# A change to a kernel

A Trainium2 kernel in raw Bass. Each change is traced through the code before it is run; then its result is given, and at the end why.

## The inputs

The reference program's inputs, by name, type and shape:

~~~text
x: float32 [50000, 64]
src: int32 [50000]
dst: int32 [50000]
edge_weight: float32 [50000]
edge_weight_n2: float32 [50000]
L0_gnn_W: float32 [64, 64]
L0_gnn_b: float32 [64]
L0_gnn_deg_coeff: float32 [2]
L0_gnn_coeff_param: float32 [3]
L0_gnn_scale_param: float32 [1]
L1_gnn_mW1: float32 [128, 128]
L1_gnn_mb1: float32 [128]
L1_gnn_mW2: float32 [128, 64]
L1_gnn_mb2: float32 [64]
L1_gnn_uW1: float32 [128, 128]
L1_gnn_ub1: float32 [128]
L1_gnn_uW2: float32 [128, 64]
L1_gnn_ub2: float32 [64]
~~~

## The kernel

This version passes the check below. Parts that the changes do not touch are left out, as marked.

~~~python
import concourse.bass as bass
from concourse import mybir
from contextlib import ExitStack
FP32 = mybir.dt.float32
INT32 = mybir.dt.int32
BF16 = mybir.dt.bfloat16
FP16 = mybir.dt.float16
ALU = mybir.AluOpType
ACT = mybir.ActivationFunctionType
AX = mybir.AxisListType
P = 128
N = 50000
E = 50000
D = 64
# ... lines 15 to 21 left out
G = 4
ESLOTS = 4
TILES = 392
GROUPS = TILES // G
# ... lines 26 to 37 left out
AHEADS = GROUPS // ESLOTS
# ... lines 39 to 43 left out
CHUNKS = -(-TILES // P)
# ... lines 45 to 50 left out
assert BLOCKS % SLOTS == 1 and SLOTS % 2 == 0 and GROUPS % 2 == 0 and TILES * P >= E and REST_E > 0
class Steps:
    def __init__(self, eng, sem, start=0):
        self.eng, self.sem, self.n, self.made = eng, sem, start, 0
    def mark(self, ins):
        self.n = self.n + 1
        self.made += 1
        ins.then_inc(self.sem, 1)
    def wait(self):
        self.eng.wait_ge(self.sem, self.n)
# ... lines 61 to 63 left out
class Semaphores:
# ... lines 65 to 69 left out
    def clear(self, sp):
        for sem in self.made:
            sp.sem_clear(sem)
    def give_back(self):
        self.ctx.close()
def began(k):
    return not isinstance(k, int) or k > 0
def count(s, k, back=0, slots=0):
    return (slots or SLOTS) * k + s + 1 - back
def has(s, k, back, slots=0):
    return not isinstance(k, int) or count(s, k, back, slots) > 0
def rows_of(tab, base, r=R):
    return tab[bass.ds(base, P * r), :].rearrange("(p r) d -> p (r d)", r=r)
def build(nc, x, src, dst, edge_weight, edge_weight_n2, W, b, deg_coeff, coeff_param, scale_param,
          mW1, mb1, mW2, mb2, uW1, ub1, uW2, ub2, out):
    ctx = ExitStack()
    with ctx:
# ... lines 87 to 90 left out
        tabs = {name: table(name, [ROWS, D]) for name in ("wh", "x1", "h1", "agg")}
        tabs["ends"] = table("ends", [2, TILES, P])
        tabs["rel"] = nc.dram_tensor("rel", [TILES, P], FP16, kind="Internal").ap()
        c = dict(
# ... lines 95 to 102 left out
            ident=sb("ident", [P, P]),
# ... lines 104 to 108 left out
            parity=sb("parity", [P, 2, GROUPS, G]),
            rel_int=sb("rel_int", [P, 2, GROUPS, G], INT32),
# ... lines 111 to 113 left out
            rel_col=sb("rel_col", [P, GROUPS, G]),
# ... lines 115 to 126 left out
            edge_f=sb("edge_f", [P, 3, GROUPS, G]),
            edge_i=sb("edge_i", [P, 2, GROUPS, G], INT32),
# ... lines 129 to 138 left out
def edge_places(nc, dve, c, done):
# ... lines 140 to 147 left out
    row_of = lambda i: c["ident"][0:3, i:i + 1]
# ... lines 149 to 155 left out
def prepare(nc, c, tabs, src, dst, edge_weight, edge_weight_n2, W, b, deg_coeff, coeff_param,
            scale_param, mW1, mb1, mW2, mb2, uW1, ub1, uW2, ub2):
    with ExitStack() as ctx:
        def sb(name, shape, dt=FP32):
            return ctx.enter_context(nc.sbuf_tensor(name, shape, dt))
        def sem(name):
            return c["sems"].new(name)
# ... lines 163 to 169 left out
        at = sb("at", [P, 2, CHUNKS])
# ... lines 171 to 175 left out
        TC = GROUPS * G
# ... lines 177 to 185 left out
        pads_made, rows_loaded, consts_loaded, mlps_loaded = (
            sem("pads_made"), sem("rows_loaded"), sem("consts_loaded"), sem("mlps_loaded"))
        pool_steps, pool_made, dve_steps = sem("pool_steps"), sem("pool_made"), sem("dve_steps")
        rows_ready, cols_done, soft_in, soft_exp, mix_in, mix_exp = (
            sem("rows_ready"), sem("cols_done"), sem("soft_in"), sem("soft_exp"), sem("mix_in"),
            sem("mix_exp"))
        stats_clear, first_ready, first_done = sem("stats_clear"), sem("first_ready"), sem("first_done")
        soft_log, cols_taken, ends_stored, blk_clear = (
            sem("soft_log"), sem("cols_taken"), sem("ends_stored"), sem("blk_clear"))
        rel_ready, rel_turned = sem("rel_ready"), sem("rel_turned")
        with nc.Block() as block:
# ... lines 197 to 222 left out
            def _(act):
# ... lines 224 to 236 left out
                for to, of in consts:
                    act.dma_start(to, of).then_inc(consts_loaded, 16)
                act.wait_ge(rows_loaded, 12 * 16)
                with nc.allow_non_contiguous_dma(reason="bias columns"):
                    for to, of in mlps:
                        act.dma_start(to, of).then_inc(mlps_loaded, 16)
# ... lines 243 to 250 left out
            def _(pool):
# ... lines 252 to 258 left out
                steps.mark(nc.gpsimd.memset(c["ident"][:], 0.0))
# ... lines 260 to 266 left out
                nc.gpsimd.affine_select(out=c["ident"][:], in_=c["ident"][:], compare_op=ALU.not_equal,
# ... lines 268 to 278 left out
            def _(pe):
                pe.wait_ge(pool_made, 8)
                pe.wait_ge(rows_ready, 1)
                for i in range(4):
                    for ch in range(CHUNKS):
                        q = P if ch < FULL else LAST_T
                        last = nc.tensor.transpose(c["bank"][i][:, ch * P:ch * P + q],
                                                   rows_f[0:q, i, ch, :], c["ident"][0:q, 0:q])
# ... lines 287 to 289 left out
                for ch in range(CHUNKS):
                    q = P if ch < FULL else LAST_T
                    nc.tensor.transpose(c["bank"][4][0:1, ch * P:ch * P + q], first[0:q, ch:ch + 1],
                                        c["ident"][0:q, 0:q])
                    nc.tensor.transpose(c["bank"][7][0:1, ch * P:ch * P + q], at[0:q, 0, ch:ch + 1],
                                        c["ident"][0:q, 0:q])
                nc.tensor.matmul(c["bank"][5][0:1, 0:CHUNKS], ones_col[:], short[:], start=True,
                                 stop=True).then_inc(first_done, 1)
                pe.wait_ge(rel_ready, 1)
                for ch in range(CHUNKS):
                    q = P if ch < FULL else LAST_T
                    last = nc.tensor.transpose(c["bank"][5][:, ch * P:ch * P + q], rel_f[0:q, ch, :],
                                               c["ident"][0:q, 0:q])
                last.then_inc(rel_turned, 1)
            @block.vector
            def _(dve):
# ... lines 306 to 315 left out
                for q, ch in ((P, slice(0, FULL)), (LAST_T, slice(FULL, CHUNKS))):
# ... lines 317 to 324 left out
                steps.link(nc.vector.tensor_scalar(at[:, 0, :], first_int[:, 1, :], float(LAST_AT), None, ALU.min))
                steps.link(nc.vector.tensor_scalar(at[:, 1, :], at[:, 0, :], 2.0, None, ALU.mult))
# ... lines 327 to 330 left out
                steps.link(nc.vector.tensor_reduce(shorts[:], c["bank"][5][0:1, 0:CHUNKS], AX.X, ALU.add))
                steps.mark(nc.vector.tensor_scalar(c["near"][:], shorts[:], 0.5, None, ALU.is_lt))
                for q, ch in [(P, i) for i in range(FULL)] + [(LAST_T, FULL)]:
                    steps.mark(nc.vector.tensor_scalar(rel_rows[0:q, ch, :], rows_f[0:q, 1, ch, :], first[0:q, ch:ch + 1], CLIP,
                                                       ALU.subtract, ALU.min))
                    steps.mark(nc.vector.tensor_scalar(rel_f[0:q, ch, :], rows_f[0:q, 1, ch, :], at[0:q, 1, ch:ch + 1], CLIP,
# ... lines 337 to 342 left out
                for i in range(2):
                    steps.mark(nc.vector.tensor_copy(flat(ef[:, i, 0:GROUPS, :]), c["bank"][i][:, 0:TC]))
                    steps.mark(nc.vector.tensor_copy(flat(c["edge_i"][:, i, 0:GROUPS, :]), c["bank"][i][:, 0:TC]))
                steps.mark(nc.vector.tensor_copy(adj[:], c["bank"][2][:, 0:TC]))
                dve.wait_ge(consts_loaded, 6 * 16)
                steps.mark(nc.vector.tensor_scalar(soft[0][:, 0:TC], c["bank"][3][:, 0:TC], dc[:, 0:1], dc[:, 1:2],
                                                   ALU.mult, ALU.add))
# ... lines 350 to 352 left out
                row_of = lambda i: c["ident"][0:3, i:i + 1]
# ... lines 354 to 362 left out
                steps.link(nc.vector.tensor_tensor(differ[:], flat(ef[:, 0, 0:GROUPS, :]),
                                                   flat(ef[:, 1, 0:GROUPS, :]), ALU.not_equal))
# ... lines 365 to 374 left out
                steps.mark(nc.vector.tensor_tensor(flat(ef[:, 2, 0:GROUPS, :]), adj[:], soft[1][:, 0:TC], ALU.mult))
                steps.link(nc.vector.tensor_scalar(c["mix"][:], cps[2][:], soft[1][:, TC:TC + 1], None, ALU.mult))
def rounds_of_blocks(eng, parts, slots=0, blocks=0):
    slots, blocks = slots or SLOTS, blocks or BLOCKS
# ... lines 379 to 381 left out
    def steps(k):
        for j in range(slots):
            for offset, part in parts:
                s, r = (j + offset) % slots, k + (j + offset) // slots
                if not isinstance(k, int) or 0 <= r * slots + s < blocks:
# ... lines 387 to 393 left out
def base_of(s, k):
    if isinstance(k, int) and k * SLOTS + s == BLOCKS - 1:
# ... lines 396 to 401 left out
class Slots:
# ... lines 403 to 406 left out
    def sem(self, name):
        return self.all.new(f"{self.tag}_{name}")
    def sems(self, name, n=SLOTS):
        return [self.sem(f"{name}{s}") for s in range(n)]
class LayerNorm:
    def __init__(self, nc, c, slots, h):
# ... lines 413 to 417 left out
        self.beside_ready = slots.sem("beside_ready")
        self.x_in = slots.sems("x_in")
        (self.total_ready, self.mean_ready, self.xc_ready, self.sq_ready, self.ssq_ready,
         self.std_ready, self.rstd_ready, self.h_ready) = (
            slots.sem(n) for n in ("total_ready", "mean_ready", "xc_ready", "sq_ready", "ssq_ready",
# ... lines 423 to 462 left out
    def dve_h_of(self, dve, s, k, to):
        dve.wait_ge(self.beside_ready, count(s, k))
        self.nc.vector.scalar_tensor_tensor(self.h[s][:, 0:to], rows(self.xc[s][:])[:, 0:to], 0.0,
                                            self.beside[s][:, 0:to].unsqueeze(2).to_broadcast([P, to, D]),
                                            ALU.max, ALU.mult).then_inc(self.h_ready, 1)
def node_phase0(nc, c, tabs, x, slots):
# ... lines 469 to 471 left out
    turned, hT_ready, wh_done, wh_ready, x1_ready = (
        slots.sem(n) for n in ("turned", "hT_ready", "wh_done", "wh_ready", "x1_ready"))
    ln.h_act_ready = slots.sem("h_act_ready")
    SPLIT = R // 2 + 1
    pads_stored = slots.sem("pads_stored")
# ... lines 477 to 481 left out
    def sync(sp):
        for name in ("wh", "x1", "h1"):
# ... lines 484 to 498 left out
    def vector(dve):
# ... lines 500 to 504 left out
        def normed(s, k):
            if began(k):
                dve.wait_ge(turned, count(s, k, SLOTS))
# ... lines 508 to 516 left out
    def gpsimd(pool):
        rows_ahead = [(g, j) for g in range(AHEADS) for j in range(G)]
        def gather_ahead(start, end):
            for g, j in rows_ahead[start:end]:
                pool.indirect_dma_start(
                    out=c["ahead"][:, g, j, :], out_offset=None, in_=x,
# ... lines 523 to 530 left out
    def scalar(act):
        def copy_hT(s, k):
            act.wait_ge(turned, count(s, k))
            if began(k):
                act.wait_ge(wh_done, count(s, k, SLOTS))
            nc.scalar.copy(hT[s][:], turn_bank[s % 2][:]).then_inc(hT_ready, 1)
        def copy_wh(s, k):
# ... lines 538 to 540 left out
            nc.scalar.copy(wh[s][:], wh_bank[s % 2][:]).then_inc(wh_ready, 1)
        def normed(s, k):
            if began(k):
                act.wait_ge(turned, count(s, k, SLOTS))
# ... lines 545 to 547 left out
    def tensor(pe):
        def turn(s, k):
# ... lines 550 to 553 left out
            for q in range(R // 2):
                last = nc.tensor.transpose(turn_bank[s % 2][:, q * P:(q + 1) * P],
                                           h[s][:, q * 2 * D:(q + 1) * 2 * D], c["ident"][:])
            last.then_inc(turned, 1)
# ... lines 558 to 569 left out
def first_phases(nc, c, tabs, x, sb):
    before, done = c["sems"], Semaphores(nc)
# ... lines 572 to 584 left out
    with ExitStack() as ctx:
        slots = Slots(nc, c, ctx, "n1")
# ... lines 587 to 589 left out
        agg_clear = slots.sem("agg_clear")
        ln.h_act_ready = slots.sem("h_act_ready")
# ... lines 592 to 594 left out
        def _(sp):
# ... lines 596 to 599 left out
            for s in range(ESLOTS):
                sp.wait_ge(edges.added[s], 16 * G * -(-(GROUPS - s) // ESLOTS))
            def store(s, k):
# ... lines 603 to 607 left out
                sp.dma_start(rows_of(tabs["h1"], base), h[s][:]).then_inc(stored[s], 16)
# ... lines 609 to 618 left out
            nc.vector.tensor_copy(c["bank"][MASK_BANK][:], c["not_before"][:]).then_inc(c["mask_ready"], 1)
# ... lines 620 to 631 left out
        def _(pool):
# ... lines 633 to 641 left out
            def clear(s, k):
                if isinstance(k, int) and k < 2:
# ... lines 644 to 661 left out
    before.give_back()
def edge_phase(nc, c, tabs):
    with ExitStack() as ctx:
        with ExitStack() as own:
            near = NearBuffers(c, Slots(nc, c, own, "e1"))
        far = EdgeBuffers(c, Slots(nc, c, ctx, "e1"), 1)
        with nc.Block() as block:
            @block.sync
            def _(sp):
                edge_sync(nc, sp, c, tabs, near, far, 1)
            @block.gpsimd
            def _(pool):
                edge_gpsimd(nc, pool, c, tabs, near, far, 1)
            @block.vector
            def _(dve):
                edge_vectors(nc, dve, c, near, far, 1)
            @block.scalar
            def _(act):
                edge_scalars(nc, act, c, near, far, 1)
            @block.tensor
            def _(pe):
                edge_tensors(nc, pe, c, near, far, 1)
def both_ways(c, eng, close, apart):
    is_near = eng.value_load(c["near"][0:1, 0:1], min_val=0, max_val=1)
    with eng.If(is_near > 0):
        close()
    with eng.Else():
        apart()
def edge_sync(nc, sp, c, tabs, near, far, layer):
    def apart():
        edge_loads(nc, sp, c, tabs, far, layer, False)
        if layer == 1:
            for s in range(ESLOTS):
                sp.wait_ge(far.added[s], 16 * G * -(-(GROUPS - s) // ESLOTS))
            def load_sums(s, k):
                if has(s, k, ESLOTS, ESLOTS):
                    sp.wait_ge(far.rows_turned, count(s, k, ESLOTS, ESLOTS))
                sp.dma_start(far.rows[s][:], tabs["agg"][bass.ds((ESLOTS * k + s) * 2 * P, 2 * P), :]
                             .rearrange("(p i) d -> p (i d)", i=2)).then_inc(far.rows_in[s], 16)
            rounds_of_blocks(sp, [(0, load_sums)], ESLOTS, TURNS)
    both_ways(c, sp, lambda: edge_loads(nc, sp, c, tabs, near, layer, True) if layer == 0 else near_sync(nc, sp, c, tabs, near),
              apart)
def edge_gpsimd(nc, pool, c, tabs, near, far, layer):
    both_ways(c, pool, lambda: edge_pool(nc, pool, c, tabs, near, layer, True) if layer == 0 else near_pool(nc, pool, c, tabs, near),
              lambda: edge_pool(nc, pool, c, tabs, far, layer, False))
def edge_vectors(nc, dve, c, near, far, layer):
    def apart():
        edge_vector(nc, dve, c, far, layer, False)
        def keep_turned(s, k):
            dve.wait_ge(far.rows_turned, count(s, k, 0, ESLOTS))
            nc.vector.tensor_copy(c["agg"][:, bass.ds((ESLOTS * k + s) * P, P)], c["bank"][s % 2][:, 0:P]
                                  ).then_inc(far.rows_kept, 1)
        if layer == 1:
            rounds_of_blocks(dve, [(0, keep_turned)], ESLOTS, TURNS)
    both_ways(c, dve, lambda: edge_vector(nc, dve, c, near, layer, True) if layer == 0 else near_vector(nc, dve, c, near), apart)
def edge_scalars(nc, act, c, near, far, layer):
    both_ways(c, act, lambda: edge_scalar(nc, act, c, near, layer, True) if layer == 0 else near_scalar(nc, act, c, near),
              lambda: edge_scalar(nc, act, c, far, layer, False))
def edge_tensors(nc, pe, c, near, far, layer):
    def apart():
        edge_tensor(nc, pe, c, far, layer, False)
        def turn_sums(s, k):
            pe.wait_ge(far.rows_in[s], 16 * (k + 1))
            if has(s, k, 2, ESLOTS):
                pe.wait_ge(far.rows_kept, count(s, k, 2, ESLOTS))
            nc.tensor.transpose(c["bank"][s % 2][:, 0:P], far.rows[s][:], c["ident"][:]).then_inc(far.rows_turned, 1)
        if layer == 1:
            rounds_of_blocks(pe, [(0, turn_sums)], ESLOTS, TURNS)
    both_ways(c, pe, lambda: edge_tensor(nc, pe, c, near, layer, True) if layer == 0 else near_tensor(nc, pe, c, near), apart)
class NearBuffers:
    def __init__(self, c, slots):
        def bufs(name, shape, n=ESLOTS, dt=FP32):
            return slots.bufs(f"near_{name}", shape, n, dt)
        self.rel = bufs("rel", [P, G * P], dt=FP16)
        self.window = bufs("window", [P, G, WK, D])
        self.ids = bufs("ids", [P, G], dt=INT32)
        self.source = bufs("source", [P, G, D])
        self.to_edge = bufs("to_edge", [P, WK, G * P], 2)
        self.to_node = bufs("to_node", [P, G, HALF], 2)
        self.endsT, self.hid = bufs("endsT", [P, G * P]), bufs("hid", [P, G * P], 2)
        self.msgs = bufs("msgs", [P, G, 2, D], 2)
        self.rel_in, self.window_in, self.source_in = (
            slots.sems(f"near_{n}", ESLOTS) for n in ("rel_in", "window_in", "source_in"))
        (self.ids_ready, self.to_edge_ready, self.to_node_ready, self.found, self.turned, self.endsT_ready, self.hid_done,
         self.hid_ready, self.mlp_done, self.msgs_ready, self.summed, self.agg_ready, self.waited) = (
            slots.sem(f"near_{n}") for n in ("ids_ready", "to_edge_ready", "to_node_ready", "found", "turned", "endsT_ready",
                                             "hid_done", "hid_ready", "mlp_done", "msgs_ready", "summed", "agg_ready", "waited"))
def near_sync(nc, sp, c, tabs, t):
    def load(s, k):
        if has(s, k, ESLOTS, ESLOTS):
            sp.wait_ge(t.to_edge_ready, WK * count(s, k, ESLOTS, ESLOTS))
        sp.dma_start(t.rel[s][:], tabs["rel"][bass.ds((ESLOTS * k + s) * G, G), :].rearrange("t e -> (t e)")
                     .partition_broadcast(P)).then_inc(t.rel_in[s], 16)
        _, firsts = nc.values_load_multi_w_load_instructions(
            c["first_i"][0:1, bass.ds((ESLOTS * k + s) * G, G)], engines=(mybir.EngineType.SP,), min_val=0,
            max_val=ROWS - WINDOW, skip_runtime_bounds_check_because=CLAMPED)
        if has(s, k, ESLOTS, ESLOTS):
            sp.wait_ge(t.found, count(s, k, ESLOTS, ESLOTS))
        for j in range(G):
            sp.dma_start(t.window[s][:, j].rearrange("p w d -> p (w d)"),
                         rows_of(tabs["h1"], firsts[j], WK)).then_inc(t.window_in[s], 16)
    rounds_of_blocks(sp, [(0, load)], ESLOTS, GROUPS)
def near_pool(nc, pool, c, tabs, t):
    def gather(s, k):
        pool.wait_ge(t.ids_ready, count(s, k, 0, ESLOTS))
        if has(s, k, ESLOTS, ESLOTS):
            pool.wait_ge(t.turned, count(s, k, ESLOTS, ESLOTS))
# ... lines 769 to 775 stand in the diff
    bank = c["bank"]
    def ids(s, k):
        if has(s, k, ESLOTS, ESLOTS):
            dve.wait_ge(t.source_in[s], 16 * G * k)
        nc.vector.tensor_copy(t.ids[s][:], c["edge_i"][:, 0, bass.ds(ESLOTS * k + s, 1), :].rearrange("p a j -> p (a j)")
                              ).then_inc(t.ids_ready, 1)
    def to_edge(s, k, w):
        if w == 0:
            dve.wait_ge(t.rel_in[s], 16 * (k + 1))
            if has(s, k, 2, ESLOTS):
                dve.wait_ge(t.found, count(s, k, 2, ESLOTS))
        nc.vector.tensor_scalar(t.to_edge[s % 2][:, w, :], t.rel[s][:], c["in_window"][:, w:w + 1], None,
                                ALU.is_equal).then_inc(t.to_edge_ready, 1)
    def to_node(s, k, pair):
        if pair == 0 and has(s, k, 2, ESLOTS):
            dve.wait_ge(t.summed, 2 * count(s, k, 2, ESLOTS))
        for j in (pair, pair + 1):
            nc.vector.tensor_scalar(t.to_node[s % 2][:, j], c["in_span"][:],
                                    c["rel_col"][:, bass.ds(ESLOTS * k + s, 1), j:j + 1].rearrange("p a j -> p (a j)"), None,
                                    ALU.is_equal).then_inc(t.to_node_ready, 1)
    def keep(s, k, odd):
        dve.wait_ge(t.mlp_done, count(s, k, 0, ESLOTS))
        if has(s, k, 2, ESLOTS):
            dve.wait_ge(t.summed, 2 * count(s, k, 2, ESLOTS))
        nc.vector.tensor_tensor(t.msgs[s % 2][:, :, odd, :], bank[3][:, 0:G * D].rearrange("p (j d) -> p j d", d=D),
                                c["parity"][:, odd, bass.ds(ESLOTS * k + s, 1), :].rearrange("p a j -> p (a j)")
                                .unsqueeze(2).to_broadcast([P, G, D]), ALU.mult).then_inc(t.msgs_ready, 1)
    places = {}
    def place(s, k):
        places[s] = nc.values_load_multi_w_load_instructions(
            c["at_i"][0:1, bass.ds((ESLOTS * k + s) * G, G)], engines=(mybir.EngineType.DVE,), min_val=0,
            max_val=LAST_AT, skip_runtime_bounds_check_because=CLAMPED)[1]
    def add(s, k, j):
        if j % 2 == 0:
            dve.wait_ge(t.summed, 2 * count(s, k, 1, ESLOTS) + j // 2 + 1)
        if j > 0 or has(s, k, 1, ESLOTS):
            dve.wait_ge(t.agg_ready, G * count(s, k, 1, ESLOTS) + j)
        here = c["agg"][:, bass.ds(places[s][j], HALF)]
        sums = bank[4 + 2 * (s % 2) + j // 2][:, j % 2 * HALF:(j % 2 + 1) * HALF]
        nc.vector.tensor_tensor(here, sums, here, ALU.add).then_inc(t.agg_ready, 1)
    def of(part, i):
        return lambda s, k: part(s, k, i)
    rounds_of_blocks(dve, [(-10, place), (-10, of(add, 0)), (-8, of(keep, 0)), (-10, of(add, 1)), (-8, of(keep, 1)),
                           (-10, of(add, 2)), (-8, of(to_node, 0)), (-10, of(add, 3)), (-8, of(to_node, 2)), (0, ids),
                           (-2, of(to_edge, 0)), (-2, of(to_edge, 1)), (-2, of(to_edge, 2))], ESLOTS, GROUPS)
def near_scalar(nc, act, c, t):
    bank = c["bank"]
    def copy_ends(s, k):
        act.wait_ge(t.turned, count(s, k, 0, ESLOTS))
# ... lines 825 to 831 stand in the diff
            act.wait_ge(t.mlp_done, count(s, k, 2, ESLOTS))
        nc.scalar.activation(t.hid[s % 2][:], bank[2][:], ACT.Relu, bias=c["mb1_col"][:, 0:1]).then_inc(t.hid_ready, 1)
    rounds_of_blocks(act, [(-6, relu), (-4, copy_ends)], ESLOTS, GROUPS)
def near_tensor(nc, pe, c, t):
    bank = c["bank"]
    def find(s, k):
# ... lines 838 to 844 stand in the diff
                    half = j % 2 * D
                    last = nc.tensor.matmul(bank[s % 2][half:half + D, j * P:(j + 1) * P], t.window[s][:, j, w, :],
                                            t.to_edge[s % 2][:, w, j * P:(j + 1) * P], start=w == 0, stop=w == WK - 1)
# ... lines 848 to 862 stand in the diff
        for half, weights in enumerate((c["mw1"], c["mw1_odd"])):
            last = nc.tensor.matmul(to[:, :, half, :], weights[:], ends[:, :, half, :], start=True, stop=True)
        last.then_inc(t.hid_done, 1)
    def message(s, k):
        pe.wait_ge(t.hid_ready, count(s, k, 0, ESLOTS))
        if has(s, k, 1, ESLOTS):
            pe.wait_ge(t.msgs_ready, 2 * count(s, k, 1, ESLOTS))
        nc.tensor.matmul(bank[3][:, 0:G * D].rearrange("p (j d) -> p j d", d=D), c["ones_rows"][:],
                         c["mb2_parts"][:].unsqueeze(1).to_broadcast([3, G, D]), start=True, stop=False)
        for j in range(G):
            last = nc.tensor.matmul(bank[3][:, j * D:(j + 1) * D], t.hid[s % 2][:, j * P:(j + 1) * P], c["mw2"][:],
                                    start=False, stop=j == G - 1)
        last.then_inc(t.mlp_done, 1)
    def sums(s, k):
        pe.wait_ge(t.to_node_ready, G * count(s, k, 0, ESLOTS))
        pe.wait_ge(t.msgs_ready, 2 * count(s, k, 0, ESLOTS))
        if has(s, k, 2, ESLOTS):
            pe.wait_ge(t.agg_ready, G * count(s, k, 2, ESLOTS))
        for j in range(G):
            to = bank[4 + 2 * (s % 2) + j // 2]
            last = nc.tensor.matmul(to[:, j % 2 * HALF:(j % 2 + 1) * HALF], t.msgs[s % 2][:, j].rearrange("p i d -> p (i d)"),
                                    t.to_node[s % 2][:, j, :], start=True, stop=True)
            if j % 2:
                last.then_inc(t.summed, 1)
    rounds_of_blocks(pe, [(-9, sums), (-3, find), (-3, turn), (-7, message), (-5, hidden)], ESLOTS, GROUPS)
class AheadBuffers:
    def __init__(self, c, slots):
        def buf(name, shape):
            return slots.bufs(f"ahead_{name}", shape, 1)[0]
        self.rows = c["ahead"]
        self.xc, self.sq, self.h, self.hT = (buf(n, [P, G * D]) for n in ("xc", "sq", "h", "hT"))
        self.total, self.mean, self.ssq, self.std, self.rstd = (
            buf(n, [P, G]) for n in ("total", "mean", "ssq", "std", "rstd"))
        (self.total_ready, self.mean_ready, self.xc_ready, self.sq_ready, self.ssq_ready, self.std_ready,
         self.rstd_ready, self.h_ready, self.turned, self.hT_ready, self.wh_done, self.copied) = (
            slots.sem(f"ahead_{n}") for n in ("total_ready", "mean_ready", "xc_ready", "sq_ready", "ssq_ready", "std_ready",
                                              "rstd_ready", "h_ready", "turned", "hT_ready", "wh_done", "copied"))
    def due(self, s, k, at):
        return s == at and (not isinstance(k, int) or k < AHEADS)
    def row(self, k):
        return self.rows[:, bass.ds(k, 1), :, :].rearrange("p g j d -> p (g j) d")
    def split(self, a):
        return a[:].rearrange("p (j d) -> p j d", d=D)
    def by_row(self, a):
        return a[:].unsqueeze(2).to_broadcast([P, G, D])
class EdgeBuffers:
    def __init__(self, c, slots, layer, early=False):
        def bufs(name, shape, dt=FP32):
            return slots.bufs(name, shape, ESLOTS, dt)
        self.src_at = layer
        self.dst_at = 1 - layer
        self.ids = bufs("ids", [P, 2, G], INT32)
        self.ef = bufs("ef", [P, 3, G])
        self.ends = bufs("ends", [P, G, 2, D])
        if layer == 0:
            self.ahead = AheadBuffers(c, slots)
        if not early:
            self.work_buffers(c, slots, layer)
    def work_buffers(self, c, slots, layer):
        def bufs(name, shape, dt=FP32):
            return slots.bufs(name, shape, ESLOTS, dt)
        self.owners = bufs("owners", [P, G * P])
        if layer == 0:
            self.rel = bufs("rel", [P, G * P], FP16)
            self.window = bufs("window", [P, G, WK, D])
            self.onehot = bufs("onehot", [P, WK, G * P])
        self.same = bufs("same", [P, G * (G + 1) // 2, P], BF16)
        self.later = bufs("later", [P, G])
        self.trashed = bufs("trashed", [P, 2, G])
        self.to = bufs("to", [P, G], INT32)
        self.sums, self.parts = bufs("sums", [P, G, D]), bufs("parts", [P, 3, G, D], BF16)
        if layer == 0:
            halves = [c["bank"][b][:].rearrange("p (h j d) -> p h j d", h=2, d=D) for b in FIND_BANKS]
            self.msgs, self.left = [a[:, 1] for a in halves], [a[:, 0] for a in halves]
        else:
            self.msgs, self.left = ([a[:] for a in bufs(n, [P, G, D])] for n in ("msgs", "left"))
        if layer == 0:
            self.prod, self.sq = bufs("prod", [P, G, D]), bufs("sq", [P, G, 2, D])
            self.dot, self.norm2, self.norm = bufs("dot", [P, G]), bufs("norm2", [P, G, 2]), bufs("norm", [P, G, 2])
            self.small = bufs("small", [P, 7, G])
        else:
            self.endsT, self.hid = bufs("endsT", [P, G * P]), bufs("hid", [P, G * P])
            self.rows, self.rows_in = bufs("rows", [P, P]), slots.sems("rows_in", ESLOTS)
            self.rows_turned, self.rows_kept = slots.sem("rows_turned"), slots.sem("rows_kept")
        self.numbers_in, self.window_in = (slots.sems(n, ESLOTS) for n in ("numbers_in", "window_in"))
        self.gathered, self.added = c["gathered"][layer], c["added"][layer]
        (self.onehot_ready, self.found, self.found_ready, self.same_ready, self.ids_ready, self.to_ready,
         self.msgs_ready, self.summed, self.sums_ready, self.steps, self.waited,
         self.ef_ready, self.apart_ready, self.away_ready, self.zeroed,
         self.high_ready, self.left_ready, self.mid_ready, self.low_ready) = (
            slots.sem(n) for n in ("onehot_ready", "found", "found_ready", "same_ready", "ids_ready", "to_ready",
                                   "msgs_ready", "summed", "sums_ready", "steps", "waited",
# ... lines 955 to 957 left out
        if layer == 0:
            self.norm2_ready, self.norm_ready = (
                slots.sem(n) for n in ("norm2_ready", "norm_ready"))
        else:
            self.turned, self.endsT_ready, self.hid_done, self.hid_ready, self.mlp_done = (
                slots.sem(n) for n in ("turned", "endsT_ready", "hid_done", "hid_ready", "mlp_done"))
        self.ends_used = self.msgs_ready if layer == 0 else self.turned
# ... lines 965 to 972 left out
    def all_gathered(self, eng, s, k, near):
        if self.is_ahead(s, near):
            eng.wait_ge(self.ahead.copied, k + 1)
# ... lines 976 to 979 left out
def edge_loads(nc, sp, c, tabs, t, layer, near):
    table = tabs["wh" if layer == 0 else "h1"]
    def numbers(s, k, end):
        return tabs["ends"][end, bass.ds((ESLOTS * k + s) * G, G), :].rearrange("t e -> (t e)").partition_broadcast(P)
    def load(s, k):
# ... lines 985 to 994 left out
        if has(s, k, ESLOTS, ESLOTS):
            sp.wait_ge(t.found, count(s, k, ESLOTS, ESLOTS))
# ... lines 997 to 1007 left out
    rounds_of_blocks(sp, [(0, load)] + [(0, clear)] * clears, ESLOTS, GROUPS)
    if clears:
        sp.wait_ge(t.zeroed, 16 * (1 + GROUPS))
def edge_pool(nc, pool, c, tabs, t, layer, near):
    gathered_tab, added_tab = (tabs["wh"], tabs["x1"]) if layer == 0 else (tabs["h1"], tabs["agg"])
    def gather_rows(s, k, j):
# ... lines 1014 to 1018 left out
        for end, at in ((0, t.src_at), (1, t.dst_at))[:1 if near else 2]:
            pool.indirect_dma_start(
                out=t.ends[s][:, j, at, :], out_offset=None, in_=gathered_tab,
                in_offset=bass.IndirectOffsetOnAxis(ap=t.ids[s][:, end, j:j + 1], axis=0),
            ).then_inc(t.gathered[s], 16)
    def gather(s, k):
        if layer == 0 and near:
            last = isinstance(k, int) and k * ESLOTS + s == GROUPS - 1
# ... lines 1027 to 1032 left out
    def scatter(s, k):
# ... lines 1034 to 1040 left out
        for j in range(G):
            pool.indirect_dma_start(
                out=added_tab, out_offset=bass.IndirectOffsetOnAxis(ap=t.to[s][:, j:j + 1], axis=0),
                in_=t.sums[s][:, j, :], in_offset=None, compute_op=ALU.add).then_inc(t.added[s], 16)
    rounds_of_blocks(pool, [(0, gather), (-3, scatter)], ESLOTS, GROUPS)
    for s in range(ESLOTS):
        pool.wait_ge(t.added[s], 16 * G * -(-(GROUPS - s) // ESLOTS))
def edge_vector(nc, dve, c, t, layer, near):
# ... lines 1049 to 1055 left out
    def lookup(s, k):
        t.numbers(dve, s, k, near)
        if has(s, k, ESLOTS, ESLOTS):
            dve.wait_ge(t.found, count(s, k, ESLOTS, ESLOTS))
# ... lines 1060 to 1092 left out
    def weigh(s, k):
# ... lines 1094 to 1104 left out
        nc.vector.scalar_tensor_tensor(t.msgs[s], t.end_rows(c, s, slice(0, G), 1, near), 1.0, a[:, 0, :].unsqueeze(2).to_broadcast([P, G, D]),
                                       ALU.mult, ALU.mult).then_inc(t.msgs_ready, 1)
        assert steps.made == weigh_steps
    def bias(s, k):
        dve.wait_ge(t.mlp_done, count(s, k, 0, ESLOTS))
        nc.vector.tensor_tensor(t.msgs[s], c["bank"][4 + s % 2][:, 0:G * D].rearrange("p (j d) -> p j d", d=D),
                                c["mb2_row"][:, :].unsqueeze(1).to_broadcast([P, G, D]),
                                ALU.add).then_inc(t.msgs_ready, 1)
# ... lines 1113 to 1118 left out
    def address(s, k):
# ... lines 1120 to 1127 left out
        nc.vector.tensor_tensor(t.to[s][:], t.trashed[s][:, 1, :], owner, ALU.add).then_inc(t.to_ready, 1)
# ... lines 1129 to 1152 left out
    rounds_of_blocks(dve, parts, ESLOTS, GROUPS)
def edge_scalar(nc, act, c, t, layer, near):
    bank = c["bank"]
    def squares(s, k, end):
        if has(s, k, ESLOTS, ESLOTS):
            act.wait_ge(t.msgs_ready, count(s, k, ESLOTS, ESLOTS))
# ... lines 1159 to 1165 left out
    def found(s, k):
        if has(s, k, ESLOTS, ESLOTS):
            act.wait_ge(t.ends_used, count(s, k, ESLOTS, ESLOTS))
        if t.is_ahead(s, near):
            act.wait_ge(t.ahead.wh_done, k + 1)
            nc.scalar.copy(t.ends[s][:, :, t.src_at, :],
                           bank[AHEAD_BANK][:, 0:G * D].rearrange("p (j d) -> p j d", d=D)).then_inc(t.ahead.copied, 1)
        act.wait_ge(t.found, count(s, k, 0, ESLOTS))
# ... lines 1174 to 1182 left out
    def copy_ends(s, k):
        act.wait_ge(t.turned, count(s, k, 0, ESLOTS))
        nc.scalar.copy(t.endsT[s][:], bank[s % 2][:]).then_inc(t.endsT_ready, 1)
    def relu(s, k):
        act.wait_ge(t.hid_done, count(s, k, 0, ESLOTS))
        nc.scalar.activation(t.hid[s][:], bank[2 + s % 2][:], ACT.Relu,
                             bias=c["mb1_col"][:, 0:1]).then_inc(t.hid_ready, 1)
    def high(s, k):
        act.wait_ge(t.msgs_ready, count(s, k, 0, ESLOTS))
        if has(s, k, ESLOTS, ESLOTS):
            act.wait_ge(t.summed, count(s, k, ESLOTS, ESLOTS))
        nc.scalar.copy(t.parts[s][:, 0], t.msgs[s]).then_inc(t.high_ready, 1)
    def mid(s, k):
        act.wait_ge(t.left_ready, count(s, k, 0, ESLOTS))
        nc.scalar.copy(t.parts[s][:, 1], t.left[s]).then_inc(t.mid_ready, 1)
    def sums(s, k):
# ... lines 1199 to 1201 left out
        nc.scalar.copy(t.sums[s][:].rearrange("p j d -> p (j d)"), bank[6 + s % 2][:, 0:G * D]).then_inc(t.sums_ready, 1)
# ... lines 1203 to 1210 left out
    def turned_ahead(s, k):
        a = t.ahead
        if a.due(s, k, 2):
            act.wait_ge(a.turned, k + 1)
            nc.scalar.copy(a.hT[:], bank[AHEAD_BANK][:, 0:G * D]).then_inc(a.hT_ready, 1)
    if layer == 0:
        parts = [(-3, mid), (-2, norms), (-3, sums)] + [(-1, found)] * near + [(-2, high)]
# ... lines 1218 to 1220 left out
    rounds_of_blocks(act, parts, ESLOTS, GROUPS)
def edge_tensor(nc, pe, c, t, layer, near):
    bank = c["bank"]
    def bank_free(s, k):
# ... lines 1225 to 1227 left out
        elif has(s, k, 2, ESLOTS):
            pe.wait_ge(t.endsT_ready, count(s, k, 2, ESLOTS))
    def find(s, k):
# ... lines 1231 to 1242 left out
        last.then_inc(t.found, 1)
    def turn(s, k):
# ... lines 1245 to 1247 left out
        for j in range(G):
            if near:
                last = nc.tensor.matmul(bank[s % 2][D:2 * D, j * P:(j + 1) * P], t.ends[s][:, j, t.src_at, :],
                                        c["ident"][:], start=True, stop=True)
            else:
                last = nc.tensor.transpose(bank[s % 2][:, j * P:(j + 1) * P],
                                           t.ends[s][:, j].rearrange("p w d -> p (w d)"), c["ident"][:])
        last.then_inc(t.turned, 1)
    def hidden(s, k):
        pe.wait_ge(t.endsT_ready, count(s, k, 0, ESLOTS))
        if has(s, k, 2, ESLOTS):
            pe.wait_ge(t.hid_ready, count(s, k, 2, ESLOTS))
        nc.tensor.matmul(bank[2 + s % 2][:], c["mw1"][:], t.endsT[s][:], start=True,
                         stop=True).then_inc(t.hid_done, 1)
    def message(s, k):
        pe.wait_ge(t.hid_ready, count(s, k, 0, ESLOTS))
        if has(s, k, 2, ESLOTS):
            pe.wait_ge(t.msgs_ready, count(s, k, 2, ESLOTS))
# ... lines 1266 to 1283 left out
    def turn_ahead(s, k):
        a = t.ahead
        if a.due(s, k, 2):
            pe.wait_ge(a.h_ready, k + 1)
            if began(k):
                pe.wait_ge(a.copied, k)
            for q in range(G // 2):
                last = nc.tensor.transpose(bank[AHEAD_BANK][:, q * P:(q + 1) * P], a.h[:, q * P:(q + 1) * P], c["ident"][:])
            last.then_inc(a.turned, 1)
# ... lines 1293 to 1306 left out
    rounds_of_blocks(pe, parts, ESLOTS, GROUPS)
def node_phase2(nc, c, tabs, out):
    with ExitStack() as ctx:
        slots = Slots(nc, c, ctx, "n2")
# ... lines 1311 to 1316 left out
        h, both = slots.bufs("h", [P, Q, 2 * D]), slots.bufs("both", [P, 2, H], 4)
        hid, outT = slots.bufs("hid", [P, 2, H], 2), slots.bufs("outT", [P, H], 2)
        h1_in, x1_in, stored = slots.sems("h1_in"), slots.sems("x1_in", 4), slots.sems("stored", 4)
        beside_ready, x1_biased, turned, hT_ready, hid_done, hid_ready, mlp_done, outT_ready, flipped, res_ready = (
            slots.sem(n) for n in ("beside_ready", "x1_biased", "turned", "hT_ready", "hid_done", "hid_ready",
                                   "mlp_done", "outT_ready", "flipped", "res_ready"))
        bank = c["bank"]
# ... lines 1324 to 1330 left out
        def _(sp):
            def store(s, k):
# ... lines 1333 to 1335 left out
                if isinstance(k, int) and k * SLOTS + s == BLOCKS - 1:
# ... lines 1337 to 1341 left out
            def load(s, k):
                if began(k):
                    sp.wait_ge(turned, count(s, k, SLOTS))
                sp.dma_start(h[s][:], pairs(tabs["h1"], (k * SLOTS + s) * BLOCK, Q)).then_inc(h1_in[s], 16)
# ... lines 1346 to 1361 left out
        def earlier(eng, sem, s, k, per=1):
            if has(s, k, 2):
                eng.wait_ge(sem, per * count(s, k, 2))
        @block.scalar
        def _(act):
            def copy_hT(s, k):
                act.wait_ge(turned, count(s, k))
                if has(s, k, 4):
                    act.wait_ge(hid_done, count(s, k, 4))
                for i in range(2):
                    nc.scalar.copy(both[s % 4][0:D, i, :], bank[s % 2][i * D:(i + 1) * D, :]).then_inc(hT_ready, 1)
            def relu(s, k):
                act.wait_ge(hid_done, count(s, k))
# ... lines 1375 to 1380 left out
        def _(dve):
            def beside(s, k):
                if has(s, k, 4):
                    dve.wait_ge(hid_done, count(s, k, 4))
# ... lines 1385 to 1401 left out
        def _(pe):
            def turn(s, k):
                pe.wait_ge(h1_in[s], 16 * (k + 1))
                earlier(pe, hT_ready, s, k, 2)
                for q in range(Q):
                    last = nc.tensor.transpose(bank[s % 2][:, q * P:(q + 1) * P], h[s][:, q, :], c["ident"][:])
                last.then_inc(turned, 1)
            def first(s, k):
# ... lines 1410 to 1414 left out
                last.then_inc(hid_done, 1)
# ... lines 1416 to 1423 left out
            def flip(s, k):
# ... lines 1425 to 1427 left out
                for q in range(Q):
                    last = nc.tensor.transpose(bank[7][:, q * P:(q + 1) * P], outT[s % 2][:, q * P:(q + 1) * P],
                                               c["ident"][:])
# ... lines 1431 to 1450 left out
~~~

## The check

Each version is built for the chip and then run in the instruction-level simulator with its race detector on. The run must end, and the outputs must be finite and agree with the reference within bounds. A version can fail by a data race, a semaphore race, a deadlock, NaN or inf, wrong values, a read of memory that it has not written, or a refusal by the build. The simulator fills memory that was never written with NaN and refuses most reads of bytes that still belong to an earlier tile. The race detector takes semaphore waits and drains, with what follows from them, as order. Queue order serves between TensorE's matmuls and transposes, except in the row-tile case below; on another engine it does not order a compute instruction's write after an earlier compute instruction's read, whatever the distance. It also counts as data races, when nothing orders them, two engines on one PSUM bank and 32-partition quadrant, reads included; two matmuls from different row tiles of one tiling mode into one bank and quadrant; and two Pool instructions in which different Q7 cores both read or both write the same 16 partitions, the cores being counted from each operand's start partition. A wait on an engine's compute instruction covers its earlier compute instructions. Most reads of SBUF or PSUM bytes last written under another tensor's name are refused, padding included.

## Change 1, to the kernel above

~~~diff
--- before.py
+++ after.py
@@ -769,7 +769,7 @@
         pool.sem_inc(t.waited, 1)
         for j in range(G):
             pool.indirect_dma_start(
-                out=t.source[s][:, j, :], out_offset=None, in_=tabs["h1"],
+                out=t.source[s][:, j ^ 1, :], out_offset=None, in_=tabs["h1"],
                 in_offset=bass.IndirectOffsetOnAxis(ap=t.ids[s][:, j:j + 1], axis=0)).then_inc(t.source_in[s], 16)
     rounds_of_blocks(pool, [(0, gather)], ESLOTS, GROUPS)
 def near_vector(nc, dve, c, t):
@@ -825,7 +825,12 @@
         act.wait_ge(t.found, count(s, k, 0, ESLOTS))
         if has(s, k, ESLOTS, ESLOTS):
             act.wait_ge(t.hid_done, count(s, k, ESLOTS, ESLOTS))
-        nc.scalar.copy(t.endsT[s][:], bank[s % 2][:]).then_inc(t.endsT_ready, 1)
+        to, found = (a.rearrange("p (j h e) -> p j h e", h=2, e=P) for a in (t.endsT[s][:], bank[s % 2][:]))
+        sources = bank[3][:, G * D:].rearrange("p (j e) -> p j e", e=P)
+        for half in range(2):
+            rows_found, rows_turned = (slice(i * D, (i + 1) * D) for i in (half, 1 - half))
+            nc.scalar.copy(to[rows_found, :, half, :], found[rows_found, :, half, :]).then_inc(t.endsT_ready, 1)
+            nc.scalar.copy(to[rows_turned, :, half, :], sources[rows_turned]).then_inc(t.endsT_ready, 1)
     def relu(s, k):
         act.wait_ge(t.hid_done, count(s, k, 0, ESLOTS))
         if has(s, k, 2, ESLOTS):
@@ -838,7 +843,7 @@
         pe.wait_ge(t.to_edge_ready, WK * count(s, k, 0, ESLOTS))
         pe.wait_ge(t.window_in[s], 16 * G * (k + 1))
         if has(s, k, 2, ESLOTS):
-            pe.wait_ge(t.endsT_ready, count(s, k, 2, ESLOTS))
+            pe.wait_ge(t.endsT_ready, 4 * count(s, k, 2, ESLOTS))
         for pair in range(0, G, 2):
             for w in range(WK):
                 for j in (pair, pair + 1):
@@ -848,15 +853,14 @@
         last.then_inc(t.found, 1)
     def turn(s, k):
         pe.wait_ge(t.source_in[s], 16 * G * (k + 1))
-        if has(s, k, 2, ESLOTS):
-            pe.wait_ge(t.endsT_ready, count(s, k, 2, ESLOTS))
-        for j in range(G):
-            half = D - j % 2 * D
-            last = nc.tensor.matmul(bank[s % 2][half:half + D, j * P:(j + 1) * P], t.source[s][:, j, :], c["ident"][:],
-                                    start=True, stop=True)
+        if has(s, k, 1, ESLOTS):
+            pe.wait_ge(t.endsT_ready, 4 * count(s, k, 1, ESLOTS))
+        for pair in range(0, G, 2):
+            last = nc.tensor.transpose(bank[3][:, G * D + pair * D:G * D + (pair + 2) * D],
+                                       t.source[s][:, pair:pair + 2].rearrange("p i d -> p (i d)"), c["ident"][:])
         last.then_inc(t.turned, 1)
     def hidden(s, k):
-        pe.wait_ge(t.endsT_ready, count(s, k, 0, ESLOTS))
+        pe.wait_ge(t.endsT_ready, 4 * count(s, k, 0, ESLOTS))
         if has(s, k, 1, ESLOTS):
             pe.wait_ge(t.hid_ready, count(s, k, 1, ESLOTS))
         ends, to = (a.rearrange("p (j h e) -> p j h e", h=2, e=P) for a in (t.endsT[s][:], bank[2][:]))
~~~

### Trace

1. The diff, hunk by hunk.
   - `near_pool.gather`: the row gathered for tile `j` now lands in `t.source[s][:, j ^ 1, :]`. Semaphore `source_in[s]` is unchanged.
   - `copy_ends`: one copy of `bank[s % 2]` becomes four copies, two from `bank[s % 2]` and two from `bank[3]` columns 256 to 511, each incrementing `endsT_ready`.
   - `find`: the `endsT_ready` threshold is multiplied by 4.
   - `turn`: four matmuls into `bank[s % 2]` become two transposes into `bank[3]` columns 256:384 and 384:512. Its `endsT_ready` wait goes from distance 2 to distance 1, times 4.
   - `hidden`: the threshold is multiplied by 4.

2. Layout. With G = 4, gathers j = 0, 1, 2, 3 write slots 1, 0, 3, 2, so all four slots are written under the same name. The transpose for `pair` = 0 reads [128, 128]. Its output partitions 0:64 hold slot 0 (tile 1) and partitions 64:128 hold slot 1 (tile 0). In `copy_ends`, half 0 takes found rows 0:64 for tiles 0 and 2, and turned rows 64:128 from `sources`, which are again tiles 0 and 2. Half 1 takes found rows 64:128 and turned rows 0:64, tiles 1 and 3. `find` wrote even tiles at partitions 0:64 and odd ones at 64:128. The four copies cover all of `endsT`, and each operand is [64, 2, 128]. Values are right if the accesses are ordered.

3. Legality. The transposes are fp32 from SBUF to PSUM with a 128-row identity, and each output is 512 bytes per partition inside one 2 KiB bank. ScalarE may read PSUM and write SBUF, and the partition starts are 0 and 64 on both sides. No buffer is added, so space does not grow.

4. Counts. `endsT_ready` gets 4 per block. Block 0 ends at 4, and `hidden` of block 0 waits 4 * 1. `turn` of block 1 waits 4 * count(block 1, back 1) = 4. `find` of block 2 waits 4. The last block, 97, brings the total to 392. All printed users of the near `endsT_ready` are scaled, so no deadlock arises from them.

5. Accumulation state in `bank[3]`. Does a transpose between message matmuls clear the written bits? `message` opens with `start=True` over columns 0:256 and finishes its four accumulating matmuls inside the same call. `turn` is a separate call on the same in-order engine. The bits may be cleared between messages, but the data in columns 0:256 stays. This suspicion closes on `start=True, stop=False` at the head of each message.

6. `bank[3]` now has three users: PE (`turn`, `message`), ACT (`copy_ends`) and DVE (`keep`). The orders per step t are:
   - PE: sums(t-9), find(t-3), turn(t-3), message(t-7), hidden(t-5).
   - ACT: relu(t-6), copy_ends(t-4).
   - DVE: add(t-10) interleaved with keep(t-8), then to_node(t-8), ids(t), to_edge(t-2).

7. PE against ACT. Can message(3), in PE step 10, write while copy_ends(6) reads? At ACT step 10, copy_ends(6) follows relu(4), which waits for `mlp_done` of block 2 and `hid_done` of block 4, issued in PE step 9. The message of PE step 9 is message(2), which comes before hidden(4). The next write, turn(7) in PE step 10, waits `4 * count(s, k, 1, ESLOTS)`, which is copy_ends(6) finished, and message(3) comes after turn(7). The steady state is therefore ordered.

8. The tail of the same pair. turn(97) runs in PE step 100, and step 101 has no turn. message(94) in step 101 waits `hid_ready` of block 94 (ACT step 100) and `msgs_ready` of block 93. copy_ends(97) stands in ACT step 101, after those. Neither message(94) nor that read waits for the other, so they can meet on `bank[3]`. This is one fault, near the end of the loop.

9. PE against DVE in an early trip. message(0) is in PE step 7. keep(0) waits `t.mlp_done` at 1 and reads `bank[3][:, 0:G * D]` in DVE step 8. PE step 8 runs find(5) and turn(5) before message(1). Does turn(5) wait for keep(0)?
   - `source_in` of block 5 leads back to ids(5), in DVE step 5, and to older turns.
   - `endsT_ready` at 4 * 5 is copy_ends(4), whose waits and those of relu(2) before it are all on PE semaphores.
   - find(5) waits `to_edge_ready` for block 5, which is DVE step 7, before keep(0) in step 8.
   - sums(-1) does not exist. In a middle trip, sums(t-9) waits for keep(t-9) and for other DVE work of step t-1, not for keep(t-8).
   
   The wait that covers keep(0) is `pe.wait_ge(t.msgs_ready, 2 * count(s, k, 1, ESLOTS))` in message(1), which PE reaches after turn(5). In the other direction keep(0) waits only for message(0). So the write of turn(5) to columns 256:512 and the read of keep(0) from columns 0:256 are unordered.

10. Disjoint columns do not help. The Trainium skill's PSUM page says a different address in the same bank and quadrant still collides, and that bank × quadrant is what needs guarding. Both accesses span all 128 partitions.

11. ACT against DVE. PE step 7 issues turn(4), message(0), hidden(2). copy_ends(4), after relu(2), becomes free from these, and keep(0) becomes free from `mlp_done` at 1. Neither `copy_ends` nor `relu` waits on `msgs_ready`, and `keep` waits on no ACT semaphore; its later wait on `summed` for block t-10 leads only to older work. Both read `bank[3]` in all quadrants, unordered. The same PSUM page counts read against read between two engines as a collision. In a middle trip, t = 50, the pair is copy_ends(46) with keep(42), and turn(47) with keep(42).

12. Remaining places. `gather` waits `turned` of the block four back, which still covers the read of `source[s]` by the transposes. `endsT[s]` is rewritten after `hid_done` of the block four back. `bank[s % 2]` is now only written by `find`, behind copy_ends two blocks back. All three close.

13. Weighing. The faults need the near branch, which the changed code exists to serve; its flag is computed from the input. On that branch the missing order between `keep` and both `turn` and `copy_ends` first appears around step 8 and recurs through the steady part of the loop, so it ranks above the tail case of step 8. Values and counts are sound, so nothing else fails earlier. The forecast is a PSUM bank conflict reported as a data race.

Verdict before the run: it fails with a data race (chance of passing: 4 in 100).

### Result

The version failed with a data race.

~~~text
PsumBankConflict: PSUM bank conflict (core 0): Activation READ(bank3) and the earlier DVE READ(bank3) both use PSUM bank 3, partitions 64-95, and nothing orders them: the earlier instruction is DVE instruction #3524 and engine Activation is only synchronized with DVE instructions through #3518.
Prior Instruction I-11364 : DVE TensorTensor wait:S[e1_near_mlp_done]>=1 out=[dt.float32@e1_near_msgs0_set+64:[[512, 128], [128, 4], [1, 64]]] in=[dt.float32@bank3_set:[[512, 128], [1, 256]], dt.float32@parity_set+392:[[784, 128], [1, 4], [0, 64]]] op=AluOpType.mult  update:S[e1_near_msgs_ready]++1
Current Instruction I-13253 : ACT TensorCopy out=[dt.float32@e1_near_endsT0_set+32768:[[512, 64], [256, 2], [1, 128]]] in=[dt.float32@bank3_set+33024:[[512, 64], [1, 256]]]  update:S[e1_near_endsT_ready]++1
~~~

## Trying a fix

Step 11 found this pair: the DVE TensorTensor waiting `e1_near_mlp_done` >= 1 is keep(0), #3524, and the ACT TensorCopy at bank3+33024 is a turned copy. ACT knows DVE only through #3518. Steps 8 and 9 name the PE sides, which also need waits.

~~~diff
--- before.py
+++ after.py
@@ -856,4 +856,6 @@
         if has(s, k, 1, ESLOTS):
             pe.wait_ge(t.endsT_ready, 4 * count(s, k, 1, ESLOTS))
+        if has(s, k, ESLOTS, ESLOTS):
+            pe.wait_ge(t.msgs_ready, 2 * count(s, k, ESLOTS, ESLOTS))
         for pair in range(0, G, 2):
             last = nc.tensor.transpose(bank[3][:, G * D + pair * D:G * D + (pair + 2) * D],
@@ -872,4 +874,6 @@
         if has(s, k, 1, ESLOTS):
             pe.wait_ge(t.msgs_ready, 2 * count(s, k, 1, ESLOTS))
+        copied = 4 * count(s, k, -3, ESLOTS)
+        pe.wait_ge(t.endsT_ready, min(copied, 4 * GROUPS) if isinstance(k, int) else copied)
         nc.tensor.matmul(bank[3][:, 0:G * D].rearrange("p (j d) -> p j d", d=D), c["ones_rows"][:],
                          c["mb2_parts"][:].unsqueeze(1).to_broadcast([3, G, D]), start=True, stop=False)
@@ -889,5 +893,5 @@
             if j % 2:
                 last.then_inc(t.summed, 1)
-    rounds_of_blocks(pe, [(-9, sums), (-3, find), (-3, turn), (-7, message), (-5, hidden)], ESLOTS, GROUPS)
+    rounds_of_blocks(pe, [(-9, sums), (-7, message), (-3, find), (-3, turn), (-5, hidden)], ESLOTS, GROUPS)
 class AheadBuffers:
     def __init__(self, c, slots):
~~~

Bank 3 now alternates: message(m), keep(m), turn(m+4), copy_ends(m+4), message(m+1). Moving message ahead of turn avoids a cycle, because copy_ends(m+4) follows relu(m+2), which needs hidden(m+2) and message(m). The tail threshold stops at 4 * 98 = 392. keep(m) needs only sums(m-2) and message(m), both issued before turn(m+4). The left-out lines of `rounds_of_blocks` and a second hidden fault remain the risk; a pass is likely. Chance of passing: 87 in 100.

The patched version passed the check.

The run confirms that the waits and the new PE order let the near branch end without a reported conflict; the patched version was not run on a chip. The patch cures the fault. Against the kernel before the change, it gives up the overlap of `turn` with `keep` and of `message` with `copy_ends`; in change 1 itself the second pair was already ordered in the steady part of the loop, by step 7. No run tested a hunk alone. "needs only sums(m-2) and message(m)" is false: earlier DVE work also needs find(m+3) and turn(m-1), both issued before turn(m+4).

## Why change 1 failed

The deciding rule is in the Trainium skill's PSUM page: two engines on one bank and 32-partition quadrant collide, reads against reads and disjoint columns included. Before the change only PE and DVE used bank 3 here, tied by `mlp_done` and by `msgs_ready` one block back. On a chip, reads that overlap would do harm: the page measured error 1004 and wrong read data.

The trace in hindsight. The forecast was right, and step 11 decided it. The failing run confirms its pair, copy_ends(4) with keep(0).

That run does not show the pair of step 9, turn(5) against keep(0), since it names one pair. In the patched version turn(5) waits `msgs_ready` at 2 * 2 = 4, which is keep(1) finished and so keep(0) too. Step 8's tail case, message(94) against copy_ends(97), is also unreported and recounts correctly; there message(94) now waits `endsT_ready` at 4 * 98 = 392, the last copy of block 97. The waits and the order of the parts within a step are printed; how `rounds_of_blocks` calls its steps is left out, so the unreported pairs rest on its adding no order of its own between the engines.

To carry over. When a change puts a second value into unused columns of a PSUM bank, list every engine that touches the bank and find the wait between each pair on a shared quadrant, reads against reads included. Check the last blocks apart, where a wait carried by a later block's part no longer exists.
